# A change to a kernel

A Trainium2 kernel in raw Bass. Each change is traced through the code before it is run; then its result is given, and at the end why.

## The inputs

The reference program's inputs, by name, type and shape:

~~~text
L0_attn_x: float32 [8, 1024, 256]
L0_attn_W_kv: float32 [256, 64]
L0_attn_g_kv: float32 [64]
L0_attn_W_kdec: float32 [64, 256]
L0_attn_W_vdec: float32 [64, 256]
L0_attn_W_q: float32 [256, 128]
L0_attn_W_qdec: float32 [128, 256]
L0_attn_W_krope: float32 [256, 512]
L0_attn_W_qrope: float32 [128, 512]
L0_attn_W_o: float32 [256, 256]
L0_ffn_Wm: float32 [256, 256]
L0_ffn_bm: float32 [256]
L0_ffn_expert_emb: float32 [32, 16]
L0_ffn_W1: float32 [16, 32, 128]
L0_ffn_b1: float32 [16, 128]
L0_ffn_W2: float32 [16, 128, 32]
L0_ffn_b2: float32 [16, 32]
L0_ffn_Wo: float32 [256, 256]
L0_ffn_bo: float32 [256]
L0_c: float32 [8, 256]
L0_wmod: float32 [256, 1536]
~~~

## The kernel

This version passes the check below. Parts that the changes do not touch are left out, as marked.

~~~python
from contextlib import ExitStack
import numpy as np
import concourse.bass as bass
from concourse import mybir
F32 = mybir.dt.float32
F32R = mybir.dt.float32r
BF16 = mybir.dt.bfloat16
ALU = mybir.AluOpType
ACT = mybir.ActivationFunctionType
AX = mybir.AxisListType
P = 128
B, T, C = 8, 1024, 256
NT = T // P
CH = C // P
NH, HD, RD = 16, 16, 32
QD = HD + RD
KVR, QR = 64, 128
HG = 4
# ... lines 19 to 22 left out
VW = 32
# ... lines 24 to 26 left out
FH, FD, NE, FI = 8, 32, 16, 128
XS = 3 * FD + 2
EPS_RMS, EPS_LN = 1e-6, 1e-5
HALF = 512
# ... lines 31 to 39 left out
def build(nc, dram):
    L = Names()
    L.x = dram["x"]
    L.w_kv = dram["w_kv"]
    L.g_kv = dram["g_kv"]
    L.w_kdec = dram["w_kdec"]
    L.w_vdec = dram["w_vdec"]
    L.w_q = dram["w_q"]
    L.w_qdec = dram["w_qdec"]
    L.w_krope = dram["w_krope"]
    L.w_qrope = dram["w_qrope"]
    L.w_o = dram["w_o"]
    L.wm = dram["wm"]
    L.bm = dram["bm"]
    L.emb = dram["emb"]
    L.w1 = dram["w1"]
    L.b1 = dram["b1"]
    L.w2 = dram["w2"]
    L.b2 = dram["b2"]
    L.wo = dram["wo"]
    L.bo = dram["bo"]
    L.cvec = dram["cvec"]
    L.wmod = dram["wmod"]
    L.cos_t = dram["cos_t"]
    L.sin_t = dram["sin_t"]
    L.out = dram["out"]
# ... lines 66 to 70 left out
    with root:
        L.mod_dram = nc.dram_tensor("mod_rows", [B, 6, C], F32, kind="Internal").ap()
        L.gt_dram = nc.dram_tensor("gate_rows", [FH * NE, T], F32, kind="Internal").ap()
        L.ident = sb("ident", [P, P])
        L.maskd = sb("maskd", [P, HALF])
        L.halves = sb("halves", [P, 2])
        L.wqs = sb("wqs", [P, CH, QR])
        L.wkvs = sb("wkvs", [P, CH, KVR])
        L.wkr = sb("wkr", [P, CH, NH * RD])
        L.wqr = sb("wqr", [QR, NH * RD])
        L.wqc = sb("wqc", [QR, NH * HD])
        L.wkvd = sb("wkvd", [P, 2, C])
        L.neg1 = sb("neg1", [1, P])
        L.ones = sb("ones", [2, P])
        L.gkv = sb("gkv", [P, 1])
        L.wos = sb("wos", [P, CH, C])
        L.wms = sb("wms", [P, CH, C])
        L.wfs = sb("wfs", [P, CH, C])
        L.embd = sb("embd", [P, 4 * NE])
        L.w1s = sb("w1s", [XS, NE, FI], F32R)
        L.w2s = sb("w2s", [P, NE, FD])
        L.b2c = sb("b2c", [P, NE])
        L.bmc = sb("bmc", [P, CH])
        L.bor = sb("bor", [P, C])
        L.cos = sb("cos", [P, T])
        L.sin = sb("sin", [P, T])
        L.rank = sb("rank", [P, NE])
        L.mhalf = sb("mhalf", [P, NT])
        L.xs = sb("xs", [P, NT, C])
        L.gate = sb("gate", [P, 2, C])
        L.moda = sb("moda", [P, 2, CH])
        L.modc = sb("modc", [P, 2, CH])
        L.stat = sb("stat", [P, NT, 6])
        L.mv = sb("mv", [P, NT, 2])
        L.vare = sb("vare", [P, NT])
        L.rstd = sb("rstd", [P, NT])
        L.kvar = sb("kvar", [P, NT])
        L.kstd = sb("kstd", [P, NT])
        L.tiny = sb("tiny", [P, 2])
        L.tstat = sb("tstat", [P, 4, 6])
        L.tmv = sb("tmv", [P, 4, 2])
        L.tvar = sb("tvar", [P, 4])
        L.tstd = sb("tstd", [P, 4])
        L.ao = sb("ao", [P, NT, C])
        L.rs = sb("rs", [P, 2, 4, HG])
        L.ps = root.enter_context(nc.psum_tensor("ps", [P, 8, HALF], F32))
        def bank(n, k=1):
            return L.ps[:, n:n + k, :].rearrange("p b c -> p (b c)")
        L.s_w = sem("s_w")
        L.s_wd = sem("s_wd")
        L.s_ws = sem("s_ws")
        L.s_wm = sem("s_wm")
        L.s_c = sem("s_c")
        L.s_out = sem("s_out")
        L.s_cv = sem("s_cv")
        L.s_w0 = sem("s_w0")
        L.s_w1 = sem("s_w1")
        L.s_wl = sem("s_wl")
        L.s_ph = sem("s_ph")
        L.s_pk = sem("s_pk")
        L.s_pw = sem("s_pw")
        L.s_pm = sem("s_pm")
        L.s_pv = sem("s_pv")
        L.s_pp = sem("s_pp")
        L.s_pa = sem("s_pa")
        routing = ["st", "ad", "rs", "xn", "hi", "lo", "r", "e", "x2", "gd", "one"]
        L.names_a = ["a_x", "a_mod", "p_rt", "p_sh", "p_add", "p_ng", "p_c2", "p_c3", "p_mq2", "p_mk2", "p_mq3", "p_mk3", "c_s", "c_exp",
                     "c_sel", "c_pv", "c_o", "c_rp", "c_rd", "c_ra", "c_rs", "c_mf", "c_row20", "c_row30", "c_row11",
                     "c_row21", "c_row31", "d0_w", "d1_one"] + [f"d0_{x}" for x in routing]
        L.names_b = ["e_l1", "e_gelu", "e_l2", "e_gb0", "e_gb1", "e_gb2", "e_gb3", "e_gy", "e_add", "e_xb", "e_nx", "e_nm",
                     "e_nst", "e_nr", "e_nn", "f_p", "f_v", "f_a", "f_sq", "f_sh", "f_rt", "f_add", "f_ks", "f_mf", "f_mq0", "f_mk0", "f_mq1",
                     "f_mk1", "f_cq", "f_ck", "f_cc", "f_ng", "f_row00", "f_row01", "f_row10", "f_one"] \
            + [f"d1_{x}" for x in routing[:-1]]
        L.S = {n: sem(n) for n in L.names_a + L.names_b}
# ... lines 145 to 147 left out
        L.bank, L.clear = bank, clear
# ... lines 149 to 151 left out
        L.lay = lay
# ... lines 153 to 157 left out
class Regions:
# ... lines 159 to 177 left out
    def place(self, L):
        self.begin("front")
        L.va = self.take("front", NT, NH, VW)
        base = self.at["front"]
        L.ht = self.take("front", CH, T)
        L.qct = self.take("front", T)
        L.ck = self.take("front", 2, T)
        L.rc = self.take("front", 2, T)
        L.rt = self.take("front", 3, 2, HALF)
        L.mx0 = self.take("front", NG, 4 * HG)
        L.mx1 = self.take("front", NG, 4 * HG, 2)
        L.mxf = self.take("front", 4 * HG)
        L.mr = self.take("front", 4, P)[0:4 * HG]
        L.gm = self.take("front", 6, 4 * FH)
        self.begin("front", base)
        L.at = self.take("front", CH, HALF)
        L.xn2 = self.take("front", 4, C)
        L.h2t = self.take("front", CH, HALF)
        L.lg, L.ea, L.eb, L.ec = [self.take("front", 4 * FH, NE) for _ in range(4)]
        L.thi = self.take("front", CH, HALF).bitcast(F32R)
        L.tlo = self.take("front", CH, HALF).bitcast(F32R)
        L.t32 = self.take("front", CH, HALF)
# ... lines 200 to 202 left out
        qk = [self.take("heads", 2, T) for _ in range(2)] + [self.take("wide", 2, T) for _ in range(6)]
        L.q2, L.k2 = qk[0::2], qk[1::2]
        self.begin("wide")
        L.x2 = self.take("wide", 2, FH, HALF)[0:XS].bitcast(F32R)
        L.gb = self.take("wide", 4, 2, HALF)
        self.begin("rest")
        L.wfg = self.take("rest", CH, C)
        L.bog = self.take("rest", C)
        own = self.at["rest"]
        L.wog = self.take("rest", CH, C)
        shared = self.at["rest"]
        L.pt = self.take("rest", PTS, 2, HALF)
        L.ot = self.take("rest", 2, HALF)
        self.begin("rest", REST_WORDS - 2 * HALF)
        L.junk_a = [self.take("rest", HALF) for _ in range(2)]
        self.begin("rest", shared)
        L.hm = self.take("rest", 4, T)
        L.ct = self.take("rest", CH, T)
        L.gy = self.take("rest", 3, HALF)
        L.kvt = self.take("rest", HALF)
# ... lines 223 to 225 left out
        L.junk_b = [part, self.take("rest", HALF)]
# ... lines 227 to 234 left out
def load_shift(sp, L, n):
    md = L.mod_dram[n:n + 1]
    for j in range(2):
        for h in range(CH):
            sp.dma_start(L.moda[:, j, h:h + 1],
                         md[:, j, h * P:(h + 1) * P].rearrange("a (p o) -> (a p) o", o=1)).then_inc(L.S["e_nm"], 16)
# ... lines 241 to 244 left out
def norm_stats(v, L):
# ... lines 246 to 252 left out
    v.tensor_scalar(L.vare[:, :], L.mv[:, :, 1], EPS_LN, None, ALU.add).then_inc(S["e_nst"], 1)
# ... lines 254 to 268 left out
PAIRS = [masked_pairs(0), [(((i, 0, pr),),) for i in range(4, 8) for pr in range(2)]]
for k, pair in enumerate(masked_pairs(1)):
    PAIRS[1].insert(2 + 2 * k, pair)
ROWS = [(0, 0), (0, 1), (1, 0), (2, 0), (3, 0), (1, 1), (2, 1), (3, 1)]
def key_range(i, n):
# ... lines 274 to 281 stand in the diff
    def __init__(self, items, banks, filled, read, rope0, moved, junk, before, alone=False):
        self.banks, self.filled, self.read, self.rope0, self.moved, self.junk = banks, filled, read, rope0, moved, junk
        self.before, self.alone = before, alone
        self.start, self.end, self.frees, self.last_masked = {}, {}, [], {}
        done, masked = {"v": 0, "a": 0}, None
        for item in items:
            e = READER.get(item[0], "v")
            self.start[item] = len(self.frees)
            for _ in range(USES.get(item[0], 1)):
                done[e] += 1
                self.frees.append((read[e], done[e]))
            self.end[item] = (read[e], done[e])
            if item[0] == "pair" and item[2][0][1] == item[2][0][0] // 4:
                self.last_masked[item], masked = masked, item
    def last(self, bank):
        n = self.banks.index(bank)
        return self.frees[max(u for u in range(len(self.frees)) if u % len(self.banks) == n)]
    def wait(self, eng, L, item):
        name, count = self.end[item]
        eng.wait_ge(L.S[name], count)
def ring_write(pe, L, R, item, k=0):
    u = R.start[item] + k
    if u >= len(R.banks):
        name, count = R.frees[u - len(R.banks)]
        pe.wait_ge(L.S[name], count)
    elif R.banks[u] in R.before:
        name, count = R.before[R.banks[u]]
        pe.wait_ge(L.S[name], count)
    return L.bank(R.banks[u % len(R.banks)])
def ring_read(eng, L, R, item, k=0):
    u = R.start[item] + k
    eng.wait_ge(L.S[R.filled], u + 1)
    return L.bank(R.banks[u % len(R.banks)])
def item_matmuls(pe, L, R, item):
    S, kind = L.S, item[0]
    if kind in USES and not USES[kind]:
        return
    if kind == "pair":
        g, parts = item[1:]
        for name, count in R.moved[g]:
            pe.wait_ge(S[name], count)
        outs = [ring_write(pe, L, R, item, hh) for hh in range(2)]
        at = 0
        for i, n, pr in parts:
            keys = key_range(i, n)
            w = keys.stop - keys.start
            for hh in range(2):
                rows = slice(HP * hh, HP * hh + QD)
                mm = pe.matmul(outs[hh][:, at:at + w], L.q2[g][rows, pr, i * P:(i + 1) * P].bitcast(F32R),
                               L.k2[g][rows, pr, keys].bitcast(F32R), start=True, stop=True)
                if (i, n, pr) == parts[-1]:
                    mm.then_inc(S[R.filled], 1)
            at += w
        return
    if kind == "kc":
        R.wait(pe, L, ("std",))
        cols = slice(item[1] * P, (item[1] + 1) * P)
        outs = [ring_write(pe, L, R, item, c) for c in range(2)]
        for c in range(2):
            rows = slice(KVR * c, KVR * c + KVR)
            pe.matmul(outs[c], L.wkvd[rows, 0, cols], L.kvt[rows, :], start=True, stop=True).then_inc(S[R.filled], 1)
        return
    if kind == "v":
        R.wait(pe, L, ("std",))
        outs = [ring_write(pe, L, R, item, c) for c in range(2)]
        for t in range(2):
            tokens = slice((2 * item[1] + t) * P, (2 * item[1] + t + 1) * P)
            for c in range(2):
                rows = slice(KVR * c, KVR * c + KVR)
                mm = pe.matmul(outs[c][:, t * C:(t + 1) * C], L.kvt[rows, tokens], L.wkvd[rows, 1, :], start=True, stop=True)
                if t:
                    mm.then_inc(S[R.filled], 1)
        return
    out = ring_write(pe, L, R, item)
    if kind == "ht":
        c, j = item[1:]
        pe.wait_ge(S["e_nn"], 4 * c + 4)
        for t in range(4):
            mm = pe.transpose(out[:, t * P:(t + 1) * P], L.xn[:, 4 * c + t, j * P:(j + 1) * P], L.ident[:, :])
    elif kind == "qct":
        c = item[1]
        R.wait(pe, L, ("ht", c, CH - 1))
        for k in range(CH):
            mm = pe.matmul(out, L.wqs[:, k, :], L.ht[:, k, half(c)], start=(k == 0), stop=(k == CH - 1))
    elif kind == "kvt":
        R.wait(pe, L, ("ht", 1, CH - 1))
        for k in range(CH):
            for c in range(2):
# ... lines 370 to 376 stand in the diff
        if isk:
            for k in range(CH):
                mm = pe.matmul(out, L.wkr[:, k, hd], L.ht[:, k, half(c)], start=(k == 0), stop=(k == CH - 1))
        else:
            mm = pe.matmul(out, L.wqr[:, hd], L.qct[:, half(c)], start=True, stop=True)
    elif kind == "sum":
        R.wait(pe, L, ("kvt",))
        for t in range(4):
            mm = pe.matmul(out[:, 2 * t:2 * t + 2], L.kvsq[:, t * P:(t + 1) * P], L.halves[:, :], start=True, stop=True)
    elif kind == "qc":
        h, c = item[1:]
        R.wait(pe, L, ("qct", c))
        mm = pe.matmul(out, L.wqc[:, h * P:(h + 1) * P], L.qct[:, half(c)], start=True, stop=True)
    elif kind == "std":
        pe.wait_ge(S["f_ks"], 1)
        for t in range(4):
            for c in range(2):
                mm = pe.matmul(out[KVR * c:KVR * c + KVR, t * P:(t + 1) * P],
                               L.kstd[:, 4 * c + t:4 * c + t + 1].broadcast_to([P, KVR]), L.ident[:, :], start=True, stop=True)
    elif kind == "row":
# ... lines 397 to 399 left out
        else:
            R.wait(pe, L, ("pair", g, *PAIRS[0][-1]))
        mm = pe.transpose(out[0:4 * HG, 0:P], L.mxf if c else L.mx0[:, g, :], L.ident[:, :])
    elif kind == "sums":
        m = item[1]
        pe.wait_ge(S["c_o"], m + 1)
        for t in range(4):
            mm = pe.transpose(out[:, t * P:(t + 1) * P], L.ot[:, m % 2, t * P:(t + 1) * P], L.ident[:, :])
    elif kind == "tr":
        c, j = item[1:]
        R.wait(pe, L, ("sums", SEQ.index((NG - 1, c))))
        for t in range(4):
            mm = pe.transpose(out[:, t * P:(t + 1) * P], L.ao[:, 4 * c + t, j * P:(j + 1) * P], L.ident[:, :])
    elif kind == "o":
        c, n = item[1:]
        R.wait(pe, L, ("tr", c, CH - 1))
        if c == 0:
            pe.wait_ge(S["d0_w"], 5)
        for t in range(2):
            for k in range(CH):
                mm = pe.matmul(out[:, t * C:(t + 1) * C], L.at[:, k, (2 * n + t) * P:(2 * n + t + 1) * P], L.wog[:, k, :],
                               start=(k == 0), stop=(k == CH - 1))
    elif kind == "tr2":
        c, j = item[1:]
        pe.wait_ge(S[f"d{c}_xn"], 4)
        for t in range(4):
            mm = pe.transpose(out[:, t * P:(t + 1) * P], L.xn2[:, t, j * P:(j + 1) * P], L.ident[:, :])
    elif kind == "tm":
        c, j = item[1:]
        R.wait(pe, L, ("tr2", c, CH - 1))
        for k in range(CH):
            mm = pe.matmul(out, L.wms[:, k, j * P:(j + 1) * P], L.h2t[:, k, :], start=(k == 0), stop=(k == CH - 1))
    elif kind == "lg":
        c = item[1]
        R.wait(pe, L, ("tm", c, CH - 1))
        for t in range(4):
            for j in range(CH):
                o = t * P + j * 4 * NE
                mm = pe.matmul(out[:, o:o + 4 * NE], L.t32[:, j, t * P:(t + 1) * P], L.embd[:, :], start=True, stop=True)
    elif kind == "gt":
        c = item[1]
        pe.wait_ge(S[f"d{c}_r"], 17)
        for t in range(4):
            mm = pe.transpose(out[:, t * P:(t + 1) * P], L.eb[:, t * FH:(t + 1) * FH, :].rearrange("p a b -> p (a b)"),
                              L.ident[:, :])
    elif kind == "out":
        n = item[1]
        pe.wait_ge(S["e_add"], 30 * (n // 2 + 1))
        for t in range(2):
            for k in range(CH):
                mm = pe.matmul(out[:, t * C:(t + 1) * C], L.ct[:, k, (2 * n + t) * P:(2 * n + t + 1) * P], L.wfg[:, k, :],
                               start=(k == 0), stop=(k == CH - 1))
    mm.then_inc(S[R.filled], 1)
def item_vector(v, L, R, item):
# ... lines 454 to 457 left out
    if kind == "pair":
        g, parts = item[1:]
        for hh in range(2):
            src = ring_read(v, L, R, item, hh)
            at = 0
            for i, n, pr in parts:
                w = key_range(i, n).stop - n * HALF
                m = (2 * hh + pr) * 4 + i % 4
                dst = L.mx1[:, g, m, n:n + 1] if i // 4 else L.mx0[:, g, m:m + 1]
# ... lines 467 to 476 left out
    elif kind == "rmax":
        g = item[1]
        R.wait(v, L, ("pair", g, *PAIRS[1][-1]))
        v.tensor_reduce(L.mxf, L.mx1[:, g, :, :], AX.X, ALU.max).then_inc(S["c_mf"] if g else S["f_mf"], 1)
    elif kind == "row":
        g, c = item[1:]
        src = ring_read(v, L, R, item)
        v.tensor_copy(L.mr[:, ROWS.index((g, c)) % 4, :], src[0:4 * HG, 0:P]).then_inc(read, 1)
    elif kind == "sums":
# ... lines 486 to 493 left out
        dst = L.ao[:, 4 * c:4 * c + 4, g * HG * HD:(g + 1) * HG * HD]
        v.tensor_tensor(dst.rearrange("p t (h d) -> p t h d", d=HD), src[:, :, :, 0:HD],
                        L.rs[:, m % 2, :, :].unsqueeze(3).broadcast_to([P, 4, HG, HD]), ALU.mult).then_inc(read, 1)
    elif kind == "rope":
        r = item[1]
        n = r - R.rope0
        src = ring_read(v, L, R, item)
        if n >= 3:
            v.wait_ge(S["p_add"] if R.rope0 else S["f_add"], n - 2)
        v.stream_shuffle(L.rt[:, r % 3, 1, :], src, SWAP).then_inc(S["p_sh"] if R.rope0 else S["f_sh"], 1)
# ... lines 504 to 510 stand in the diff
                        ALU.add).then_inc(read, 1)
    elif kind == "kvt":
        src = ring_read(v, L, R, item)
        v.tensor_copy(L.kvt, src).then_inc(S["f_sq"], 1)
        v.wait_ge(S["f_sq"], 1)
        v.tensor_tensor(L.kvsq, src, L.kvt, ALU.mult).then_inc(read, 1)
    elif kind == "sum":
        src = ring_read(v, L, R, item)
        v.tensor_scalar(L.kvar[:, :].rearrange("p (c t) -> p t c", c=2), src[:, 0:NT].rearrange("p (t c) -> p t c", c=2), 1.0 / KVR, EPS_RMS, ALU.mult, ALU.add).then_inc(read, 1)
    elif kind == "std":
        src = ring_read(v, L, R, item)
        v.wait_ge(S["f_sq"], 1)
        v.tensor_tensor(L.kvt, src, L.kvt, ALU.mult).then_inc(read, 1)
    elif kind == "o":
# ... lines 525 to 529 left out
        v.tensor_tensor(rows, src, rows, ALU.add).then_inc(read, 1)
        R.wait(v, L, item)
        for t in range(2):
            v.bn_stats(L.tstat[:, 2 * n + t, :], L.xs[:, 4 * c + 2 * n + t, :]).then_inc(S[f"d{c}_st"], 1)
    elif kind == "stats":
# ... lines 535 to 539 left out
        v.tensor_scalar(L.tvar[:, :], L.tmv[:, :, 1], EPS_LN, None, ALU.add).then_inc(S[f"d{c}_st"], 1)
# ... lines 541 to 546 left out
    elif kind == "tr2":
# ... lines 548 to 551 left out
        v.tensor_scalar(L.h2t[:, j, :], src, L.modc[:, 1, j:j + 1], L.modc[:, 0, j:j + 1], ALU.mult,
                        ALU.add).then_inc(read, 1)
# ... lines 554 to 558 left out
    elif kind == "lg":
        src = ring_read(v, L, R, item)
        v.tensor_copy(L.lg.rearrange("p a b -> p (a b)"), src).then_inc(read, 1)
        R.wait(v, L, item)
# ... lines 563 to 567 left out
    elif kind == "out":
# ... lines 569 to 572 left out
        v.tensor_tensor(rows, src, rows, ALU.add).then_inc(read, 1)
def item_scalar(act, nc, L, R, item):
# ... lines 575 to 584 left out
    elif kind == "tm":
# ... lines 586 to 588 left out
        R.wait(act, L, item)
        nc.scalar.copy(L.thi[:, j, :], L.t32[:, j, :]).then_inc(S[f"d{c}_hi"], 1)
    elif kind == "qct":
        src = ring_read(act, L, R, item)
        nc.scalar.copy(L.qct[:, half(item[1])], src).then_inc(read, 1)
    elif kind == "qc":
# ... lines 595 to 597 left out
    elif kind == "kc":
# ... lines 599 to 603 left out
            src = ring_read(act, L, R, item, c).rearrange("p (t h d) -> p t h d", t=2, d=HD)
            for t in range(2):
                ins = nc.scalar.copy(L.va[:, 4 * c + 2 * item[1] + t, :, 0:HD], src[:, t, :, :])
            ins.then_inc(read, 1)
def item_pool(g, L, R, item):
# ... lines 609 to 615 stand in the diff
        g.wait_ge(turned, n + 1)
        R.wait(g, L, item)
# ... lines 618 to 623 stand in the diff
        g.tensor_tensor(L.rc[:, isk, half(c)], L.rt[:, r % 3, 0, :], L.rt[:, r % 3, 1, :], ALU.add).then_inc(added, 1)
    elif kind == "sum":
        R.wait(g, L, item)
        g.tensor_tensor(L.kstd[:, :], L.kvar[:, :], L.mhalf[:, :], ALU.pow).then_inc(S["f_ks"], 1)
# ... lines 628 to 637 left out
def move_rope(sp, L, g, k, done):
    dst = (L.q2, L.k2)[k][g]
    for h in range(HG):
        base = HP * (h % 2)
        sp.dma_start(dst[base:base + RD, h // 2, :], L.rc[RD * h:RD * h + RD, k, :]).then_inc(done, 16)
def move_content(sp, L, k, heads, done):
    dst, src = (L.q2, L.k2)[k], (L.cq, L.ck)[k]
    for head in heads:
        base, h = HP * (head % 2) + RD, head % 8
        sp.dma_start(dst[head // HG][base:base + HD, head % HG // 2, :],
                     src[HD * h:HD * h + HD, head // 8, :]).then_inc(done, 16)
# ... lines 649 to 654 left out
def move_neg(sp, L, g, done):
    for hh in range(2):
        sp.dma_start(L.k2[g][HP * hh + MROW:HP * hh + MROW + 1, :, :].rearrange("o h (t p) -> o (h t) p", p=P),
                     L.neg1[:, :].unsqueeze(1).broadcast_to([1, 2 * NT, P])).then_inc(done, 16)
# ... lines 659 to 667 left out
def move_gates(sp, L, R, c):
    R.wait(sp, L, ("gt", c))
    sp.dma_start(L.gt_dram[:, half(c)], L.gt[c]).then_inc(L.S[f"d{c}_gd"], 16)
def front_queries(sp, L, R):
    S = L.S
    move_neg(sp, L, 0, S["f_ng"])
    R.wait(sp, L, ("qc", 0, 1))
    move_content(sp, L, 0, range(HG), S["f_cq"])
    sp.wait_ge(S["f_add"], 2)
    move_rope(sp, L, 0, 0, S["f_mq0"])
def front_keys(sp, L, R):
    S = L.S
    R.wait(sp, L, ("kc", 0))
    move_content(sp, L, 1, range(HG), S["f_ck"])
    sp.wait_ge(S["f_add"], 4)
    move_rope(sp, L, 0, 1, S["f_mk0"])
def front_second(sp, L):
    S = L.S
    move_neg(sp, L, 1, S["f_ng"])
    for k in range(2):
        move_content(sp, L, k, range(HG, 2 * HG), S["f_cc"])
        sp.wait_ge(S["f_add"], 4 + 2 * k + 2)
        move_rope(sp, L, 1, k, S["f_m" + "qk"[k] + "1"])
def front_row(sp, L, R, g, c):
    R.wait(sp, L, ("row", g, c))
    move_row(sp, L, g, c, L.S[f"f_row{g}{c}"])
FRONT_MOVED = {0: [("f_mq0", 16 * HG), ("f_mk0", 16 * HG), ("f_cq", 16 * HG), ("f_ck", 16 * HG)],
               1: [("f_mq1", 16 * HG), ("f_mk1", 16 * HG), ("f_cc", 16 * 2 * HG)]}
def choose(v, L, c, k):
# ... lines 697 to 730 left out
    elif k == 13:
        ins = v.tensor_tensor(ea, ea, eb, ALU.add)
    elif k == 14:
        v.wait_ge(S[f"d{c}_e"], 1)
        ins = v.tensor_reduce(z, ec, AX.X, ALU.add)
# ... lines 736 to 742 left out
class Opening:
    def __init__(self, nc, e):
# ... lines 745 to 748 left out
        self.wmo = e.lay.view("rest", 1280, CH, 6 * C)
        self.ct = e.lay.view("rest", 4352, CH, B)
        self.cs = e.lay.view("rest", 4368, CH, B)
        self.m01 = e.lay.view("rest", 5376, 2 * C)[0:B]
        self.m25 = e.lay.view("rest", 8448, 4, C)[0:B]
        self.g1 = e.lay.view("rest", 0, 2, C)[0:B]
# ... lines 755 to 767 stand in the diff
            (e.wkvs[:, :, :], e.w_kv.rearrange("(k p) n -> p k n", p=P)),
            (e.wqr[:, :], e.w_qrope), (e.cos[:, :], e.cos_t), (e.sin[:, :], e.sin_t),
            (e.wqc[:, :], e.w_qdec), (e.wkr[:, :, :], e.w_krope.rearrange("(k p) n -> p k n", p=P)),
        ] + [(e.wkvd[KVR * k:KVR * k + KVR, n, :], w) for k in range(2) for n, w in enumerate((e.w_kdec, e.w_vdec))] \
            + [(e.gkv[KVR * k:KVR * k + KVR, :], e.g_kv.rearrange("(p o) -> p o", o=1)) for k in range(2)]
        w1t = self.w1t
        self.late = [
# ... lines 775 to 779 left out
            (e.w2s[:, :, :], e.w2.rearrange("e i o -> i e o")),
            (e.bmc[:, :], e.bm.rearrange("(k p) -> p k", p=P)),
            (e.bor[:, :], e.bo.partition_broadcast(P)),
        ] + [(e.b2c[FD * k:FD * k + FD, :], e.b2.rearrange("e o -> o e")) for k in range(4)]
# ... lines 784 to 805 stand in the diff
        g.memset(e.ident[:, :], 0.0).then_inc(e.s_c, 1)
        g.memset(e.maskd[:, :], 0.0).then_inc(e.s_c, 1)
        g.memset(e.mhalf[:, :], -0.5).then_inc(e.s_c, 1)
        g.memset(e.neg1[:, :], -1.0).then_inc(e.s_c, 1)
        g.memset(e.ones[:, :], 1.0).then_inc(e.s_c, 1)
        for k in range(NE):
            g.memset(e.rank[:, k:k + 1], float(NE - k)).then_inc(e.s_c, 1)
        g.wait_ge(e.s_c, 3)
        g.affine_select(out=e.ident[:, :], in_=e.ident[:, :], compare_op=ALU.not_equal, fill=1.0,
                        base=0, pattern=[[-1, P]], channel_multiplier=1).then_inc(e.s_c, 1)
        g.affine_select(out=e.maskd[:, HALF - P:], in_=e.maskd[:, HALF - P:], compare_op=ALU.is_ge, fill=NEG,
                        base=0, pattern=[[-1, P]], channel_multiplier=1).then_inc(e.s_c, 1)
        g.wait_ge(e.s_c, self.consts)
# ... lines 819 to 821 left out
        for item in self.items:
            item_pool(g, e, self.R, item)
        g.wait_ge(e.s_pw, 1)
        g.tensor_tensor(self.w1l, self.w1t, self.w1h.bitcast(F32), ALU.subtract).then_inc(e.s_pw, 1)
    def scalar(self, act):
# ... lines 827 to 842 stand in the diff
            act.dma_start(e.w1s[a:b, :, :].bitcast(F32), src[a:b, :, :].bitcast(F32)).then_inc(e.s_ws, 16)
    def tensor(self, pe):
        e, R = self.e, self.R
        def modulation(n):
            for k in range(CH):
                mm = pe.matmul(e.bank(n)[0:B, :], self.cs[:, k, :], self.wmo[:, k, n * HALF:(n + 1) * HALF],
                               start=(k == 0), stop=(k == CH - 1))
# ... lines 850 to 855 stand in the diff
            if item[0] in ("kvt", "rope"):
                pe.wait_ge(e.s_w, self.early_done)
            if item == ("sum",):
                pe.wait_ge(e.s_ph, 1)
# ... lines 860 to 868 stand in the diff
        modulation(2)
        for item in self.second[1:]:
            item_matmuls(pe, e, R, item)
    def vector(self, v):
        e, R = self.e, self.R
# ... lines 874 to 890 stand in the diff
        ga = m[:, 0::3, :]
        v.wait_ge(e.s_pm, 1)
        self.R.wait(v, e, self.second[-1])
        v.tensor_scalar(m[:, 2, :], m[:, 2, :], 1.0, None, ALU.add).then_inc(e.s_pm, 1)
# ... lines 895 to 901 left out
        v.scalar_tensor_tensor(out=ga, in0=g1, scalar=-1.0, in1=g2, op0=ALU.add, op1=ALU.mult).then_inc(e.s_pm, 1)
SEQ = [(0, 0), (1, 0), (0, 1), (2, 0), (3, 0), (1, 1), (2, 1), (3, 1)]
MAIN = [(g, c, j) for g, c in SEQ for j in range(4 * c + 4)]
NM = len(MAIN)
NU = 2 * 2 * NE * 2
NQ = NU // 2
AHEAD = 2
EARLY = 3
PLACES = [(1, 0), (2, 0), (3, 0), (5, 0), (7, 0)]
PLACES += [(s, part) for s in range(9, 37) for part in range(2 - s % 2)]
def attend_slots(img):
    slots = [([], [], []) for _ in range(NM)]
    if img:
        slots[1][1].extend([("out", 2), ("out", 3)])
        places = PLACES
        pairs = [("pair", 1, *p) for p in PAIRS[1][AHEAD:AHEAD + 5]]
        pairs += [("pair", g, *p) for g in (2, 3) for p in PAIRS[0]]
        pairs += [("pair", 1, *p) for p in PAIRS[1][AHEAD + 5:]]
        pairs += [("pair", g, *p) for g in (2, 3) for p in PAIRS[1]]
    else:
# ... lines 922 to 932 stand in the diff
    ropes = {s: ("rope", 8 + k) for k, s in enumerate((0, 2, 3, 4, 5, 6, 7, 8) if img else (3, 5, 6, 7, 8, 9, 10, 11))}
    for (s, part), pair in zip(places, pairs):
        if part and img and s and s in ropes:
            slots[s][1].append(ropes.pop(s))
        slots[s][part].append(pair)
    for s, rope in ropes.items():
        slots[s][1].append(rope)
    for s, g in ((21, 1), (29, 2), (37, 3)):
        slots[s][0].insert(0, ("rmax", g))
    for s, row in ((13, (2, 0)), (17, (3, 0)), (21, (1, 1)), (29, (2, 1)), (37, (3, 1))):
        slots[s][2].append(("row", *row))
    for m, gc in enumerate(SEQ[:-1]):
        last = max(s for s, step in enumerate(MAIN) if step[:2] == gc)
        slots[last + 2][2].append(("sums", m))
    slots[27][1].append(("tr", 0, 0))
    slots[28][1].append(("tr", 0, 1))
    slots[32][1].append(("o", 0, 0))
    slots[33][1].extend([("o", 0, 1), ("stats", 0)])
    slots[34][1].append(("xn", 0))
    slots[37][1].extend([("tr2", 0, 0), ("tr2", 0, 1)])
    slots[38][1].append(("tm", 0, 0))
    slots[39][1].extend([("tm", 0, 1), ("tlo", 0, 0)])
    slots[40][1].extend([("tlo", 0, 1), ("lg", 0), ("chain", 0, 1), ("chain", 0, 2)])
    slots[41][1].append(("exp", 0))
    for k in range(3, 18):
        slots[41 + (k - 3) // 3][1].append(("chain", 0, k))
    slots[46][2].append(("gt", 0))
    return slots
def expert_slots(img):
    slots = [[] for _ in range(NQ)]
# ... lines 963 to 994 left out
    at(25, ("kc", 1), ("rope", 4))
    at(26, ("rope", 5))
    at(27, ("rope", 6), ("rope", 7))
    wanted = [(0, p) for p in PAIRS[0] + PAIRS[1]] + [(1, p) for p in PAIRS[0] + PAIRS[1][:AHEAD]]
    steps = [28, 30, 32, 34, 35] + [37, 38, 39, 41, 42, 44, 45, 47, 48, 49, 50, 51, 52] + [53, 55, 57, 59, 60, 61, 62]
    for q, (g, p) in zip(steps, wanted):
        at(q, ("pair", g, *p))
    at(36, ("row", 0, 0))
    at(53, ("rmax", 0))
    at(63, ("row", 0, 1), ("row", 1, 0))
    return slots
# ... lines 1006 to 1012 left out
def all_images(nc, L, O):
    bank, S = L.bank, L.S
    PVB, L2, HM, GB, GY = 4, 4, 4, 4, 3
    moved = {0: [], 1: [], 2: [("p_mq2", 16 * HG), ("p_mk2", 16 * HG), ("p_c2", 16 * 8)], 3: [("p_mq3", 16 * HG), ("p_mk3", 16 * HG), ("p_c3", 16 * 8)]}
    aslots, eslots, RA, RE = [], [], [], []
    for img in range(B):
        aslots.append(attend_slots(img))
        eslots.append(expert_slots(img))
        before = {5: ("e_gy", NQ), 6: RE[-1].last(6), 7: RE[-1].last(7)} if img else {b: O.R.last(b) for b in (5, 6, 7)}
        RA.append(Ring([item for slot in aslots[img] for part in slot for item in part], (6, 7, 5), "c_rp",
                       {"v": "c_rd", "a": "c_ra"}, 8, moved, L.junk_a, before))
        RE.append(Ring([item for slot in eslots[img] for item in slot] + [("out", 2), ("out", 3)] * (img + 1 == B), (6, 7),
                       "f_p", {"v": "f_v", "a": "f_a"}, 0, FRONT_MOVED, L.junk_b,
                       {6: RA[img].last(6), 7: RA[img].last(7)}))
    diag = [j >= 4 * c for g, c, j in MAIN]
    diag_upto = [2 * sum(diag[:N + 1]) for N in range(NM)]
    with nc.Block() as block:
        @block.tensor
        def _(pe):
            def scores(img, N, pr):
# ... lines 1033 to 1035 left out
                if j == 0 and pr == 0:
# ... lines 1037 to 1041 left out
                        pe.wait_ge(S["p_ng"], 64)
                    elif c == 0:
                        pe.wait_ge(S["f_ng"], 64)
                if u >= 2:
                    pe.wait_ge(S["c_exp"], u - 1)
# ... lines 1047 to 1053 stand in the diff
                    pe.wait_ge(S[name], count)
                for hh in range(2):
                    rows = slice(HP * hh, HP * hh + MROW + 1)
                    mm = pe.matmul(bank(2 * (u % 2) + hh)[:, 0:HALF - f],
                                   L.k2[g][rows, pr, j * P:(j + 1) * P],
                                   L.q2[g][rows, pr, c * HALF + f:(c + 1) * HALF], start=True, stop=True)
                mm.then_inc(S["c_s"], 1)
            def values(img, N):
# ... lines 1062 to 1066 left out
                if N == 0 and img:
                    pe.wait_ge(S["e_gy"], NQ - 1)
                    RE[img - 1].wait(pe, L, ("v", 1))
                elif N == 0:
                    pe.wait_ge(S["f_one"], 2)
                    O.R.wait(pe, L, ("v", 1))
                    name, count = O.R.last(PVB)
                    pe.wait_ge(S[name], count)
                if j == 0 and SEQ.index((g, c)):
                    pe.wait_ge(S["c_o"], SEQ.index((g, c)))
                for h in range(HG):
                    u = 2 * N + h // 2
                    mm = pe.matmul(bank(PVB)[h * VW:(h + 1) * VW, f:HALF], L.va[:, j, HG * g + h, :],
                                   L.pt[:, u % PTS, h % 2, f:HALF], start=(j == 0), stop=(j == 4 * c + 3))
                mm.then_inc(S["c_pv"], 1)
            def inner(u):
# ... lines 1083 to 1090 left out
                for k in range(2):
                    mm = pe.matmul(bank(2 * (u % 2) + k), L.w1s[:, e, :], L.x2[:, c, 4 * j + 2 * p + k, :],
                                   start=True, stop=True)
                mm.then_inc(S["e_l1"], 1)
            def outer(img, q):
# ... lines 1096 to 1099 left out
                elif q == 1:
                    name, count = RA[img].last(L2 + 1)
                    pe.wait_ge(S[name], count)
                else:
                    pe.wait_ge(S["c_o"], len(SEQ))
                for h in range(4):
                    mm = pe.matmul(bank(L2 + q % 2)[FD * h:FD * h + FD, :], L.w2s[:, e, :],
                                   L.hm[:, (2 * q + h // 2) % HM, (h % 2) * HALF:(h % 2 + 1) * HALF],
                                   start=True, stop=True)
                mm.then_inc(S["e_l2"], 1)
            O.tensor(pe)
            for img in range(B):
                for s, (between, behind, front) in enumerate(aslots[img]):
                    if img == 0 and s == 36:
                        pe.wait_ge(L.s_wd, 64)
                        pe.wait_ge(L.s_ws, 64)
                        pe.wait_ge(L.s_wl, O.late_done)
# ... lines 1117 to 1141 left out
        def _(act):
# ... lines 1143 to 1155 left out
            def outputs(m, N):
# ... lines 1157 to 1159 left out
                nc.scalar.copy(L.ot[:, m % 2, :], bank(PVB)).then_inc(S["c_o"], 1)
            def gelu(u):
# ... lines 1162 to 1166 left out
                nc.scalar.activation(L.hm[:, u % HM, :], bank(2 * (u % 2), 2), ACT.Gelu).then_inc(S["e_gelu"], 1)
# ... lines 1168 to 1184 left out
        def _(v):
            def gated(q):
                c, j, e, _ = unit(2 * q)
# ... lines 1188 to 1193 left out
                if e == 0:
                    dst = L.ct[:, j, c * HALF:(c + 1) * HALF]
                else:
                    if k > GY:
                        v.wait_ge(S["e_add"], k - GY)
                    dst = L.gy[:, k % GY, :]
                v.scalar_tensor_tensor(out=dst, in0=bank(L2 + q % 2), scalar=L.b2c[:, e:e + 1],
                                       in1=L.gb[:, q // 2 % GB, q % 2, :], op0=ALU.add,
                                       op1=ALU.mult).then_inc(S["e_gy"], 1)
            def add_last(q):
                c, j, e, _ = unit(2 * q)
                k = 15 * (q // NE) + e
                v.wait_ge(S["e_add"], k - 1)
                dst = L.ct[:, j, c * HALF:(c + 1) * HALF]
                v.tensor_tensor(dst, dst, L.gy[:, k % GY, :], ALU.add).then_inc(S["e_add"], 1)
            O.vector(v)
            O.R.wait(v, L, O.second[-1])
            for img in range(B):
                for s, (between, behind, front) in enumerate(aslots[img]):
                    if s == 0 and img:
# ... lines 1214 to 1220 stand in the diff
                            v.wait_ge(L.s_wl, O.late_done)
                        v.wait_ge(S["a_mod"], 96)
                        for k in range(CH):
                            v.tensor_tensor(L.wog[:, k, :], L.wos[:, k, :], L.gate[:, 0, :],
# ... lines 1225 to 1228 left out
                for q in range(NQ):
# ... lines 1230 to 1233 left out
                    if q == 8 and img + 1 < B:
                        norm_first(v, L)
                    if q == 9 and img + 1 < B:
                        norm_stats(v, L)
                    if q in (10, 11) and img + 1 < B:
# ... lines 1239 to 1247 left out
        def _(g):
            def select(N):
                _, c, j = MAIN[N]
# ... lines 1251 to 1257 left out
            def add(q):
                c, j, e, _ = unit(2 * q)
# ... lines 1260 to 1263 left out
                dst = L.ct[:, j, c * HALF:(c + 1) * HALF]
                g.tensor_tensor(dst, dst, L.gy[:, k % GY, :], ALU.add).then_inc(S["e_add"], 1)
            O.gpsimd(g)
            bog = L.bog[:, :].unsqueeze(1).broadcast_to([P, 4, C])
            for img in range(B):
# ... lines 1269 to 1277 left out
                for q in range(NQ):
                    if q == 0:
                        g.wait_ge(S["d0_xn"], 4)
                        g.wait_ge(S["d0_w"], 5)
                        g.tensor_tensor(L.xs[:, 0:4, :], L.xs[:, 0:4, :], bog, ALU.add).then_inc(S["e_xb"], 1)
# ... lines 1283 to 1288 left out
                    if q == 17:
                        g.wait_ge(S["d1_xn"], 4)
                        g.tensor_tensor(L.xs[:, 4:8, :], L.xs[:, 4:8, :], bog, ALU.add).then_inc(S["e_xb"], 1)
# ... lines 1292 to 1294 left out
        def _(sp):
            def store(img, c, R):
                dst = L.out[img:img + 1].rearrange("a (t p) c -> p (a t) c", p=P)
                for n in (2 * c, 2 * c + 1):
                    R.wait(sp, L, ("out", n))
                    sp.dma_start(dst[:, 2 * n:2 * n + 2, :], L.xs[:, 2 * n:2 * n + 2, :]).then_inc(L.s_out, 16)
            def load_rows(img):
# ... lines 1302 to 1312 left out
                for k, j in enumerate((2, 5)):
                    sp.dma_start(L.gate[:, k, :], md[:, j, :].broadcast_to([P, C])).then_inc(S["a_mod"], 16)
            def load_gates(g):
                c, j, e, _ = unit(4 * g)
                if g >= GB:
                    sp.wait_ge(S["e_gy"], 2 * (g - GB) + 2)
                for h in range(4):
                    row = (4 * j + h) * NE + e
# ... lines 1321 to 1333 left out
            def first_heads_in():
                O.R.wait(sp, L, ("qc", 1, 1))
                O.R.wait(sp, L, ("kc", 1))
# ... lines 1337 to 1345 left out
            for img in range(B):
# ... lines 1347 to 1356 left out
                if img == 0:
                    sp.wait_ge(L.s_pm, 7)
                    sp.dma_start(L.mod_dram[:, 2:6, :], O.m25).then_inc(L.s_wm, 16)
                    sp.wait_ge(L.s_wm, 32)
                load_rows(img)
                for g, c in ROWS[3:]:
                    RA[img].wait(sp, L, ("row", g, c))
# ... lines 1364 to 1375 left out
                for g in range(NQ // 2):
# ... lines 1377 to 1379 left out
                    if g == 5 and more:
                        R.wait(sp, L, ("tr", 1, CH - 1))
# ... lines 1382 to 1402 left out
            sp.wait_ge(L.s_out, 64 * B)
# ... lines 1404 to 1425 left out
~~~

## The check

Each version is built for the chip and then run in the instruction-level simulator with its race detector on. The run must end, and the outputs must be finite and agree with the reference within bounds. A version can fail by a data race, a semaphore race, a deadlock, NaN or inf, wrong values, a read of memory that it has not written, or a refusal by the build. The simulator fills memory that was never written with NaN and refuses most reads of bytes that still belong to an earlier tile.

## Change 1, to the kernel above

~~~diff
--- before.py
+++ after.py
@@ -274,8 +274,8 @@
     return slice(n * HALF, min((n + 1) * HALF, (i + 1) * P))
 def half(c):
     return slice(c * HALF, (c + 1) * HALF)
-def rope_of(r):
-    return r // 4, r // 2 % 2, r % 2
+def rope_of(r, keys_first):
+    return r // 4, (r // 2 + keys_first) % 2, r % 2
 USES = {"pair": 2, "kc": 2, "v": 2, "rmax": 0, "stats": 0, "xn": 0, "tlo": 0, "chain": 0, "exp": 0}
 READER = {kind: "a" for kind in ("qct", "qc", "kc", "v", "tr", "tm")}
 class Ring:
@@ -370,7 +370,7 @@
                 mm = pe.matmul(out[KVR * c:KVR * c + KVR, :], L.wkvs[:, k, :], L.ht[:, k, half(c)], start=(k == 0),
                                stop=(k == CH - 1))
     elif kind == "rope":
-        g, isk, c = rope_of(item[1])
+        g, isk, c = rope_of(item[1], R.alone)
         if g < 2:
             R.wait(pe, L, ("ht", c, CH - 1) if isk else ("qct", c))
         hd = slice(g * HG * RD, (g + 1) * HG * RD)
@@ -504,7 +504,7 @@
         v.tensor_tensor(L.rt[:, r % 3, 0, :], src, L.cos[:, half(r % 2)], ALU.mult).then_inc(read, 1)
     elif kind == "ht":
         c, j = item[1:]
-        if item == ("ht", 0, 0):
+        if item == ("ht", 0, 0) and not R.alone:
             v.wait_ge(S["e_nm"], 64)
         src = ring_read(v, L, R, item)
         v.tensor_scalar(L.ht[:, j, half(c)], src, L.moda[:, 1, j:j + 1], L.moda[:, 0, j:j + 1], ALU.mult,
@@ -609,7 +609,8 @@
     S, kind = L.S, item[0]
     if kind == "rope":
         r = item[1]
-        n, isk, c = r - R.rope0, r // 2 % 2, r % 2
+        n = r - R.rope0
+        _, isk, c = rope_of(r, R.alone)
         shuffled, turned, added = [S[x] for x in (("p_sh", "p_rt", "p_add") if R.rope0 else ("f_sh", "f_rt", "f_add"))]
         g.wait_ge(shuffled, n + 1)
         g.tensor_tensor(L.rt[:, r % 3, 1, :], L.rt[:, r % 3, 1, :], L.sin[:, half(c)], ALU.mult).then_inc(turned, 1)
@@ -618,6 +619,7 @@
         if r in (4, 6, 12, 14):
             g.wait_ge(S[("p_m" if R.rope0 else "f_m") + "qk"[isk] + ("2" if R.rope0 else "0")], 16 * HG)
         if r == 8 and not R.alone:
+            g.wait_ge(S["f_mq1"], 16 * HG)
             g.wait_ge(S["f_mk1"], 16 * HG)
         if r == 0 and not R.alone:
             g.wait_ge(S["d1_x2"], 16 * 24)
@@ -755,13 +757,14 @@
         self.g2 = e.lay.view("rest", 768, 2, C)[0:B]
         self.wmod = e.wmod.rearrange("(k p) n -> p k n", p=P)
         items = [("ht", c, j) for c in range(2) for j in range(CH)]
-        items += [("kvt",), ("qct", 0), ("qct", 1), ("sum",), ("rope", 0), ("rope", 1), ("std",), ("qc", 0, 0), ("qc", 0, 1)]
-        items += [("kc", 0), ("rope", 2), ("rope", 3), ("v", 0), ("v", 1), ("qc", 1, 0), ("qc", 1, 1), ("kc", 1)]
-        items += [("rope", r) for r in range(4, 8)]
+        items += [("rope", 0), ("rope", 1), ("kvt",), ("qct", 0), ("qct", 1), ("sum",), ("rope", 2), ("rope", 3), ("std",)]
+        items += [("qc", 0, 0), ("qc", 0, 1), ("kc", 0), ("v", 0), ("v", 1), ("rope", 4), ("rope", 5)]
+        pairs = [("pair", 0, *p) for p in PAIRS[0]]
+        items += pairs[0:1] + [("qc", 1, 0)] + pairs[1:2] + [("qc", 1, 1)] + pairs[2:3] + [("kc", 1)]
+        items += pairs[3:4] + [("rope", 6)] + pairs[4:5] + [("rope", 7)]
         self.items = items
-        self.first = [("pair", 0, *p) for p in PAIRS[0]]
-        self.second = [("row", 0, 0)] + [("pair", 1, *p) for p in PAIRS[0][:EARLY]]
-        self.R = Ring(items + self.first + self.second, (3, 4, 5, 6, 7), "f_p", {"v": "f_v", "a": "f_a"}, 0, FRONT_MOVED,
+        self.second = [("row", 0, 0)] + [("pair", 0, *p) for p in PAIRS[1][:EARLY]]
+        self.R = Ring(items + self.second, (3, 4, 5, 6, 7), "f_p", {"v": "f_v", "a": "f_a"}, 0, FRONT_MOVED,
                       e.junk_b, {}, True)
         self.early = [
             (e.wqs[:, :, :], e.w_q.rearrange("(k p) n -> p k n", p=P)),
@@ -784,22 +787,30 @@
         self.consts = 6 + NE + 2
         self.early_done, self.late_done = 16 * len(self.early), 16 * len(self.late)
     def sync(self, sp):
-        e, R = self.e, self.R
+        e, R, S = self.e, self.R, self.e.S
         sp.dma_start(self.ct[:, 0, :], e.cvec[:, 0:P].rearrange("b p -> p b")).then_inc(e.s_cv, 16)
         sp.dma_start(self.ct[:, 1, :], e.cvec[:, P:C].rearrange("b p -> p b")).then_inc(e.s_cv, 16)
         sp.dma_start(self.wmo[:, :, 0:HALF], self.wmod[:, :, 0:HALF]).then_inc(e.s_w0, 16)
         load_rows_in(sp, e, 0)
         for dst, src in self.early:
             sp.dma_start(dst, src).then_inc(e.s_w, 16)
-        sp.wait_ge(e.s_pv, 2)
+        sp.dma_start(self.wmo[:, :, HALF:], self.wmod[:, :, HALF:]).then_inc(e.s_w1, 16)
+        for dst, src in self.late:
+            sp.dma_start(dst, src).then_inc(e.s_wl, 16)
+        move_neg(sp, e, 0, S["f_ng"])
+        sp.wait_ge(e.s_pv, 4)
         sp.dma_start(e.mod_dram[:, 0:2, :].rearrange("b j c -> b (j c)"), self.m01).then_inc(e.s_wm, 16)
-        sp.wait_ge(e.s_wm, 16)
-        load_shift(sp, e, 0)
-        sp.dma_start(self.wmo[:, :, HALF:], self.wmod[:, :, HALF:]).then_inc(e.s_w1, 16)
-        front_queries(sp, e, R)
-        front_keys(sp, e, R)
-        front_second(sp, e)
-        front_row(sp, e, R, 0, 0)
+        for g in range(2):
+            for k in (1, 0):
+                if g:
+                    move_content(sp, e, k, range(HG, 2 * HG), S["f_cc"])
+                sp.wait_ge(S["f_add"], 4 * g + 4 - 2 * k)
+                move_rope(sp, e, g, k, S["f_m" + "qk"[k] + str(g)])
+                if (g, k) == (0, 0):
+                    move_neg(sp, e, 1, S["f_ng"])
+                    sp.wait_ge(e.s_wm, 16)
+                if (g, k) == (1, 1):
+                    front_row(sp, e, R, 0, 0)
     def gpsimd(self, g):
         e = self.e
         g.memset(e.embd[:, :], 0.0).then_inc(e.s_c, 1)
@@ -827,16 +838,20 @@
         nc, e = self.nc, self.e
         act.wait_ge(e.s_cv, 32)
         nc.scalar.activation(self.cs[:, :, :], self.ct[:, :, :], ACT.Silu).then_inc(e.s_pa, 1)
-        for dst, src in self.late:
-            act.dma_start(dst, src).then_inc(e.s_wl, 16)
         for item in self.items:
             item_scalar(act, nc, e, self.R, item)
+            if item == ("qc", 0, 1):
+                self.R.wait(act, e, item)
+                move_content(act, e, 0, range(HG), e.S["f_cq"])
+            if item == ("kc", 0):
+                self.R.wait(act, e, item)
+                move_content(act, e, 1, range(HG), e.S["f_ck"])
         act.wait_ge(e.s_wl, self.late_done)
         nc.scalar.copy(self.w1h, self.w1t).then_inc(e.s_pw, 1)
         act.wait_ge(e.s_c, 1)
         for k in range(4):
             act.dma_start(e.embd[FD * k:FD * k + FD, NE * k:NE * k + NE], e.emb).then_inc(e.s_wd, 16)
-        act.wait_ge(e.s_pp, 3)
+        act.wait_ge(e.s_pp, 4)
         nc.scalar.copy(self.m25.rearrange("b j c -> b (j c)"), e.bank(1, 2)[0:B, :]).then_inc(e.s_pm, 1)
         act.wait_ge(e.s_pw, 2)
         for src, a, b in ((self.w1h, 0, 32), (self.w1l, 32, 64), (self.w1h, 64, 97), (self.w1l, 97, 98)):
@@ -850,6 +865,11 @@
             mm.then_inc(e.s_pp, 1)
         pe.wait_ge(e.s_pa, 1)
         pe.wait_ge(e.s_w0, 16)
+        for n in range(2 * CH):
+            for k in range(CH):
+                mm = pe.matmul(e.bank(1)[:, n * B:(n + 1) * B], self.wmo[:, k, n * P:(n + 1) * P], self.cs[:, k, :],
+                               start=(k == 0), stop=(k == CH - 1))
+        mm.then_inc(e.s_pp, 1)
         modulation(0)
         pe.wait_ge(e.s_c, self.consts)
         for item in self.items:
@@ -860,9 +880,8 @@
             if item == ("kc", 0):
                 pe.wait_ge(e.s_pk, 1)
             item_matmuls(pe, e, R, item)
-        for item in self.first:
-            item_matmuls(pe, e, R, item)
         pe.wait_ge(e.s_w1, 16)
+        pe.wait_ge(e.s_pv, 2)
         modulation(1)
         for item in self.second[:1]:
             item_matmuls(pe, e, R, item)
@@ -874,17 +893,21 @@
         v.wait_ge(e.s_c, self.consts)
         v.tensor_reduce(e.halves[:, :], e.ident[:, :].rearrange("p (c k) -> p c k", c=2), AX.X,
                         ALU.add).then_inc(e.s_ph, 1)
-        v.wait_ge(e.s_pp, 1)
-        v.tensor_copy(self.m01, e.bank(0)[0:B, :]).then_inc(e.s_pv, 1)
-        v.wait_ge(e.s_pv, 1)
-        v.tensor_scalar(self.m01[:, C:], self.m01[:, C:], 1.0, None, ALU.add).then_inc(e.s_pv, 1)
         norm_first(v, e)
         norm_stats(v, e)
+        shift = e.bank(1)[:, 0:2 * CH * B].rearrange("p (j h b) -> p j h b", j=2, h=CH)
+        v.wait_ge(e.s_pp, 1)
+        v.tensor_copy(e.moda[:, 0, :], shift[:, 0, :, 0]).then_inc(e.s_pv, 1)
+        v.tensor_scalar(e.moda[:, 1, :], shift[:, 1, :, 0], 1.0, None, ALU.add).then_inc(e.s_pv, 1)
+        v.wait_ge(e.s_pp, 2)
+        v.tensor_copy(self.m01, e.bank(0)[0:B, :]).then_inc(e.s_pv, 1)
+        v.wait_ge(e.s_pv, 3)
+        v.tensor_scalar(self.m01[:, C:], self.m01[:, C:], 1.0, None, ALU.add).then_inc(e.s_pv, 1)
         norm_rows(v, e, 0)
         norm_rows(v, e, 1)
         v.wait_ge(e.s_w, self.early_done)
         v.tensor_scalar(e.wkvd[:, :, :], e.wkvd[:, :, :], e.gkv[:, 0:1], None, ALU.mult).then_inc(e.s_pk, 1)
-        for item in self.items + self.first + self.second:
+        for item in self.items + self.second:
             item_vector(v, e, R, item)
     def modulated_gates(self, v):
         e, m, g1, g2 = self.e, self.m25, self.g1, self.g2
@@ -922,11 +945,11 @@
         per_slot = [(0, 2), (1, 2), (2, 3), (3, 2), (4, 3), (5, 3), (8, 2), (9, 1), (10, 2), (11, 2), (12, 3), (13, 1), (14, 2), (15, 1),
                     (16, 2), (17, 2), (18, 2), (19, 1), (20, 2)] + [(s, 1 if s in (22, 23, 27, 29, 31, 33) else 2) for s in range(21, 37)]
         places = [(s, 2 * k // n) for s, n in per_slot for k in range(n)]
-        second = [("pair", 1, *p) for p in PAIRS[1]]
-        pairs = [("pair", 1, *p) for p in PAIRS[0][EARLY:]] + [("pair", 0, *p) for p in PAIRS[1]]
+        early, second = [("pair", 0, *p) for p in PAIRS[1][EARLY:]], [("pair", 1, *p) for p in PAIRS[1]]
+        pairs = early[:1] + [("pair", 1, *p) for p in PAIRS[0]] + early[1:]
         pairs += second[:5] + [("pair", 2, *p) for p in PAIRS[0]] + second[5:6] + [("pair", 3, *p) for p in PAIRS[0]] + second[6:]
         pairs += [("pair", g, *p) for g in (2, 3) for p in PAIRS[1]]
-        slots[0][2].append(("row", 1, 0))
+        slots[2][1].append(("row", 1, 0))
         slots[6][0].append(("rmax", 0))
         slots[6][1].append(("row", 0, 1))
     assert len(places) == len(pairs)
@@ -1047,7 +1070,7 @@
                 elif img:
                     pe.wait_ge(S["e_gelu"], NU - 1 + u)
                 elif u == 0:
-                    pe.wait_ge(L.s_pv, 1)
+                    pe.wait_ge(L.s_pv, 3)
                     pe.wait_ge(L.s_pm, 1)
                 else:
                     name, count = O.R.last(3)
@@ -1214,7 +1237,7 @@
                         gated(NQ - 1)
                     for item in between + behind + front:
                         item_vector(v, L, RA[img], item)
-                    if s == 10 and img == 0:
+                    if s == 7 and img == 0:
                         O.modulated_gates(v)
                     if s == 22:
                         if img == 0:
~~~

### Trace

1. Hunks in diff order.
- `rope_of(r, keys_first)` swaps the key and query ropes when the ring is `alone`. It is used by PE and Pool and touches `rc`, `rt`.
- The vector `ht` wait on `e_nm` is skipped when `R.alone`.
- Pool at `r == 8` also waits for `f_mq1`.
- `Opening` items are reordered: ropes 0 and 1 first, pairs of head group 0 interleaved, and `second` holds early pairs of group 0.
- `sync` is rewritten: late loads and `wmo[:, :, HALF:]` go early, `load_shift` is gone, and the group moves run in a loop.
- `scalar` issues `f_cq` and `f_ck` itself; `s_pp` target 3 becomes 4.
- PE adds a 32-column shift product in bank 1, and waits `s_pv` 2 before `modulation(1)`.
- Vector writes `moda` from bank 1; `m01` follows; the `s_pv` total is 4.
- `attend_slots` pairs and row slot change; `scores` waits `s_pv` 3; `modulated_gates` moves to slot 7.

2. Rope indexing. With keys first, r = 0,1 give (g 0, key, c 0/1), r = 2,3 give group 0 queries, r = 4,5 group 1 keys, r = 6,7 group 1 queries. Does Pool overwrite `rc` too early? At r = 4, isk is 1, so `"f_m" + "qk"[isk] + "0"` is `f_mk0` at 64, the move that read `rc[:, 1]`. At r = 6 it is `f_mq0`, which read `rc[:, 0]`. Rope 8 of image 0 writes `rc[:, 0]`, last read by `move_rope(1, 0)`, and the added `g.wait_ge(S["f_mq1"], 16 * HG)` covers it. The indexing holds.

3. Rope 0 on PE: isk, c = 0, so `R.wait(pe, L, ("ht", c, CH - 1))` asks for `ht` (0, 1), and `if item[0] in ("kvt", "rope")` waits for the weights. Rope 2 asks for `("qct", 0)`, which precedes it in `items`. Both are satisfied.

4. Shift product. For n = 0..3, PE writes `bank(1)[:, 8n:8n+8]`, 128 partitions, K = 128, two matmuls each. Each n has its own start, and the group finishes before the next one starts, so clearing the bits of the bank loses nothing; the Trainium skill, PSUM page, says the start clears bits and not data. n = 2j + h matches `"p (j h b) -> p j h b"`. Columns 0 to 511 of `wmo` arrive under `s_w0`. The values equal those that `load_shift` fetched for image 0.

5. `s_pp` and `s_pv` counts. `s_pp`: shift 1, modulation 0 makes 2, 1 makes 3, 2 makes 4; `act.wait_ge(e.s_pp, 4)` agrees. `s_pv`: two `moda` writes, the `m01` copy, then the add, 4 in all. `v.wait_ge(e.s_pv, 3)` comes before any `ht` read of `moda`, so the dropped `e_nm` wait is replaced on that engine. Bank 1 is rewritten only after `pe.wait_ge(e.s_pv, 2)`, and bank 0 by scores only after `s_pv` 3. No bank conflict here.

6. Group 0 moves. Act does `self.R.wait(act, e, item)` after `("qc", 0, 1)` and after `("kc", 0)`, then four DMAs each, giving 64 on `f_cq` and 64 on `f_ck`, what `FRONT_MOVED[0]` expects. Sync gives `f_mk0` after `f_add` 2 and `f_mq0` after `f_add` 4: `4 * g + 4 - 2 * k` is 2, then 4. Consistent.

7. Group 1 moves, where waits were removed. The old sync had `R.wait(sp, L, ("qc", 0, 1))` in `front_queries` and `R.wait(sp, L, ("kc", 0))` in `front_keys`, both before `front_second`. The new sync calls neither function. What now orders the group 1 content moves?
At (g, k) = (1, 1) the first statement is `move_content(sp, e, k, range(HG, 2 * HG), S["f_cc"])`. For heads 4 to 7, h = head % 8 is 4 to 7 and `head // 8` is 0, so it reads `ck[64:128, 0, :]`, 16 rows a head. Key content of heads 0 to 7 is plane 0, and item `("kc", 0)` fills it: its matmuls use `cols = slice(0, 128)`, and act's group 0 move of heads 0 to 3 from that same plane waits for exactly this item.

8. The sync trip by hand: issue loads; `move_neg` 0; `s_pv` 4; store `m01`; (0,1): `f_add` 2, `move_rope`; (0,0): `f_add` 4, `move_rope`, `move_neg` 1, `s_wm` 16; (1,1): `move_content` at once. Only after it comes `sp.wait_ge(S["f_add"], 6)`, since 4 + 4 - 2 = 6. So before the read, sync has observed ropes 0 to 3 added and the modulation rows stored.

9. Could `f_add` 4 imply `("kc", 0)`? The items run `("rope", 2), ("rope", 3), ("std",)`, then `("qc", 0, 0), ("qc", 0, 1), ("kc", 0)`. Rope 3 precedes all of them. Pool's addition of rope 3 waits for that item's vector read and its shuffle, neither of which waits for `kc`. PE additionally needs `R.wait(pe, L, ("std",))` before the `kc` matmuls, and act must then copy them into `ck`. `s_wm` counts the `m01` store, which depends on the modulation and on vector's work before it, not on `kc`. So there is no path from act's `ck` writes to this DMA read.

10. Could act's group 0 move order it? That DMA is on the other issuing queue, with `f_ck`, and sync never waits for `f_ck`. The DMA page of the skill leaves completion semaphores as the only ordering between DMAs, and here the producer is not even a DMA. The later `R.wait` inside `front_row` comes after the read.
In time, the DMA may start once rope 3 is added and `s_wm` is met, and nothing says that std, two `qc` and then `kc` are done by then. The read probably precedes or overlaps the writes. What it would pick up is unwritten `ck`, a read that the simulator refuses; if act's copies have begun by then, the detector meets the unordered pair first.

11. The query side, (1, 0): `move_content` of `cq` follows `front_row(sp, e, R, 0, 0)`, whose row comes after the group 0 pairs, which wait `f_cq`. So `qc` (0, 1) is done. Only the key side is open.

12. Remaining places. Deadlock in `sync`: rope 6 on Pool needs `f_mq0`, already issued; row (0, 0) needs the pairs, and their moves are issued by act and sync earlier; no cycle. Pair counts: 8 minus 3 moved early, with group 1's full `PAIRS[0]` now in the slots. Whether `m01` (words 5376 to 5887 of "rest") meets `kvsq` or `junk_b` now that `ht` no longer waits for its store rests on left-out lines. `modulated_gates` at slot 7 still waits `s_pm` and the last ring item.

13. Weighing: the one certain fault is the `ck` read for heads 4 to 7, unordered with act's `("kc", 0)` copy, on every schedule. A refused read of unwritten bytes is its consequence if the DMA comes before the copy, and ranks second. The forecast is a data race reported in SBUF between the sync DMA and ScalarE.

Verdict before the run: it fails with a data race (chance of passing: 5 in 100).

### Result

The version failed with a data race.

~~~text
RaceCondition: Single-core race (core 0)
READ(neg1) without proper synchronization with prior op WRITE(neg1) which is Pool instruction #9, but this READ is only synchronized with Pool instructions through #4. The current op is SDMA packets on HWDGE queue of SP (qSPDynamicHW) engines 0,1,2,3,4,5,6,7,8,9,10,11,12,13,14,15 (#34 on engine 0).
Prior Instruction I-31896 :  PL Memset out=[dt.float32@neg1_set:[[128, 1], [1, 128]]] mode=Const constant=3212836864  update:S[s_c]++1
Current Instruction I-35876 :  SP DMACopy out=[dt.float32@heads_set+198656:[[4096, 1], [128, 16], [1, 128]]] in=[dt.float32@neg1_set:[[128, 1], [0, 16], [1, 128]]] queue=qSPDynamicHW mode=Copy oob_is_err=True cce_op=AluOpType.bypass single_packet=False ant_dge_precooked=False  update:S[f_ng]+=16
~~~

## Trying a fix

The message says the SP DMA that reads `neg1` (adding to `f_ng`) knows Pool only through instruction 4, while the `neg1` memset is Pool instruction 9. In the rewritten `sync`, `move_neg(sp, e, 0, S["f_ng"])` stands before `sp.wait_ge(e.s_pv, 4)`. Formerly it followed the `s_pv` wait, whose increments vector makes after `s_c` reaches `self.consts`. The moved line set the race off; issued loads supply no order with Pool. Placing it behind `s_pv` 4 supplies that order without another semaphore. The second `move_neg` already stands there. The same slip, a source read before its producer is awaited, is step 9's: group 1's content move reads `ck` without `("kc", 0)`. Its wait is restored; act's count there also covers `("qc", 0, 1)`.

~~~diff
--- before.py
+++ after.py
@@ -798,10 +798,11 @@
         for dst, src in self.late:
             sp.dma_start(dst, src).then_inc(e.s_wl, 16)
+        sp.wait_ge(e.s_pv, 4)
         move_neg(sp, e, 0, S["f_ng"])
-        sp.wait_ge(e.s_pv, 4)
         sp.dma_start(e.mod_dram[:, 0:2, :].rearrange("b j c -> b (j c)"), self.m01).then_inc(e.s_wm, 16)
         for g in range(2):
             for k in (1, 0):
                 if g:
+                    R.wait(sp, e, ("kc", 0))
                     move_content(sp, e, k, range(HG, 2 * HG), S["f_cc"])
                 sp.wait_ge(S["f_add"], 4 * g + 4 - 2 * k)
~~~

Vector's `s_pv` increments follow its wait for every constant, so the `neg1` read is ordered. The `ck` read now follows act's copies. The new wait closes no cycle: `("kc", 0)` needs nothing that sync issues after it, and the four `f_ng` increments remain 64. The remaining risk is an overlap in left-out lines, chiefly `m01` against `kvsq` or `junk_b` while its store runs, or another fault that the first one hid. Chance of passing: 77 in 100.

The patched version failed with a data race.

~~~text
RaceCondition: Single-core race (core 0)
READ(wide) without proper synchronization with prior op WRITE(wide) that updates f_cc to 16, but this READ only waited on f_cc >= 0. The prior op is SDMA packets on HWDGE queue of SP (qSPDynamicHW) engines 0,1,2,3,4,5,6,7,8,9,10,11,12,13,14,15 (#47 on engine 0).
Prior Instruction I-35894 :  SP DMACopy wait:S[f_a]>=6 out=[dt.float32@wide_set+395264:[[12288, 16], [1, 1024]]] in=[dt.float32@front_set+983040:[[15248, 16], [1, 1024]]] queue=qSPDynamicHW mode=Copy oob_is_err=True cce_op=AluOpType.bypass single_packet=False ant_dge_precooked=False  update:S[f_cc]+=16
[cut]
~~~

### A second try, on top of the first

The first fault is gone: another, hidden behind it, shows. The prior instruction waits for `f_a` 6 (two `qct`, two `qc`, two `kc` reads), the restored wait, and is the first of eight `f_cc` moves, into `wide`, where `k2[1]` lies. The reader is cut; it is likely PE's first group 1 pair. The change filled `second` with group 0 pairs and handed all group 1 pairs to `RA[0]`, whose `moved` holds `1: []`. `FRONT_MOVED[1]` was formerly awaited by the opening's group 1 pairs; now PE waits for none of `f_mq1`, `f_mk1`, `f_cc`. Those waits belong once after `second`, ahead of the attention code on PE. Putting them in `RA[0]` would repeat them late, where left-out lines may clear the counts.

~~~diff
--- before.py
+++ after.py
@@ -890,4 +890,6 @@
         for item in self.second[1:]:
             item_matmuls(pe, e, R, item)
+        for name, count in FRONT_MOVED[1]:
+            pe.wait_ge(e.S[name], count)
     def vector(self, v):
         e, R = self.e, self.R
~~~

PE then knows all sixteen group 1 moves, 64 + 64 + 128, before any attention matmul reads `q2[1]` or `k2[1]`. No cycle follows: sync's last moves need row (0, 0) and rope 7, whose matmuls PE issues earlier. The waits stand where the early group 1 pairs formerly made them. What remains is a third hidden fault in left-out lines, such as the `m01` store against scratch space. Chance of passing: 80 in 100.

The patched version passed the check.

The run confirms the three orderings together; no run tested the `ck` wait alone, and the patched version was not run on a chip. It adds more order than needed: PE holds even group 0's attention work until group 1's moves end. "PE waits for none" is too wide: pairs in `RE` still wait through `FRONT_MOVED`. The reason against `RA[0]` guessed at left-out lines.

## Why change 1 failed

A DMA needs a semaphore path from another engine's write of its source, even a constant that Pool sets once, and a reader on another engine than the one that issued the DMA needs one from the DMA that fills its operand. The first rule comes from the message, and the Trainium skill's architecture overview agrees: only semaphores order engines. Before the change the `s_pv` wait and `FRONT_MOVED` protected these lines. On a chip the DMA could copy stale bytes into the `MROW` rows of `k2[0]`, if it ran before the memset; not run.

The trace in hindsight. The verdict, a data race, was right, but through another cause: `neg1` is never examined.

Step 8 lists "`move_neg` 0" before `s_pv` 4 and never asks who writes its source.

Step 10, "the detector meets the unordered pair first", did not come about for `ck`: the run stopped at the `neg1` pair.

Step 13, "the one certain fault is the `ck` read", is false: the `neg1` read is unordered too, as is the read that the second run reported. The reported `neg1` race is SP DMA against Pool, not "ScalarE".

Step 12, "8 minus 3", is false: `PAIRS[1]` is 8 plus the inserted `masked_pairs(1)`. The step also counts group 1's `PAIRS[0]` into the slots without asking what those pairs wait for. The second run reported an unawaited `f_cc` move, and the patched version, with the missing waits on PE, passes.

The `ck` race of steps 7 to 10 stands in the printed code; no run shows it, as the first try mended it together with `neg1`.

Step 12's doubt on `m01` rested on left-out lines; the passing run reports no fault there.

To carry over. When a DMA is moved ahead of a semaphore wait, list what that wait ordered through other engines, including constants set once by Pool, and check that each source the DMA reads, and the earlier uses of the bytes it writes, are still ordered with it. Add a wait only where no order is left. When work moves to another ring, check that the waits it made move with it or that another wait covers them.
